# A change to a kernel

A Trainium2 kernel in raw Bass for eight cores. Each change is traced through the code before it is run; then its result is given, and at the end why.

## The inputs

From the reference program:

~~~python
kernel_name = 'mk_seq_preln_d1_jaxref_2048_6dfbfe'
def setup_inputs(seed: int = 0):
    np.random.seed(seed)
    _w = jnp.asarray
    def _L0_attn_setup():
        import jax, jax.numpy as jnp
        import numpy as np
        IN_FEATURES = 2048
        HEAD_NUM = 64
        D = IN_FEATURES // HEAD_NUM
        SCALE = float(np.sqrt(D))
        key = jax.random.key(seed)
        ks = jax.random.split(key, 9)
        F = IN_FEATURES
        x = jax.random.normal(ks[0], (4, 1024, F), dtype=jnp.float32)
        w = lambda k: jax.random.normal(k, (F, F), dtype=jnp.float32) * 0.02
        b = lambda k: jax.random.normal(k, (F,), dtype=jnp.float32) * 0.01
        return {'x': x, 'Wq': w(ks[1]), 'bq': b(ks[2]), 'Wk': w(ks[3]), 'bk': b(ks[4]), 'Wv': w(ks[5]), 'bv': b(ks[6]), 'Wo': w(ks[7]), 'bo': b(ks[8])}
    _L0_attn_in = _L0_attn_setup()
    def _L0_ffn_setup():
        import jax, jax.numpy as jnp
        import numpy as np
        DIM = 2048
        HID = 5632
        ZERO_POINT = 128.0
        def _qlinear(x, wq, scale):
            W = (wq.astype(jnp.float32) - ZERO_POINT) * scale[:, None]
            return jnp.einsum('bsd,hd->bsh', x, W)
        key = jax.random.key(seed)
        ks = jax.random.split(key, 7)
        B, S = (4, 2048)
        sg = jax.random.uniform(ks[1], (HID,)) * (0.02 / np.sqrt(DIM)) + 0.0001
        su = jax.random.uniform(ks[3], (HID,)) * (0.02 / np.sqrt(DIM)) + 0.0001
        sd = jax.random.uniform(ks[5], (DIM,)) * (0.02 / np.sqrt(HID)) + 0.0001
        return {'x': jax.random.normal(ks[0], (B, S, DIM), dtype=jnp.float32), 'wq_gate': jax.random.randint(ks[2], (HID, DIM), 0, 256, dtype=jnp.int32), 's_gate': sg, 'wq_up': jax.random.randint(ks[4], (HID, DIM), 0, 256, dtype=jnp.int32), 's_up': su, 'wq_down': jax.random.randint(ks[6], (DIM, HID), 0, 256, dtype=jnp.int32), 's_down': sd}
    _L0_ffn_in = _L0_ffn_setup()
    _d = {
        "L0_attn_x": _L0_attn_in["x"],
        "L0_attn_Wq": _L0_attn_in["Wq"],
        "L0_attn_bq": _L0_attn_in["bq"],
        "L0_attn_Wk": _L0_attn_in["Wk"],
        "L0_attn_bk": _L0_attn_in["bk"],
        "L0_attn_Wv": _L0_attn_in["Wv"],
        "L0_attn_bv": _L0_attn_in["bv"],
        "L0_attn_Wo": _L0_attn_in["Wo"],
        "L0_attn_bo": _L0_attn_in["bo"],
        "L0_ffn_wq_gate": _L0_ffn_in["wq_gate"],
        "L0_ffn_s_gate": _L0_ffn_in["s_gate"],
        "L0_ffn_wq_up": _L0_ffn_in["wq_up"],
        "L0_ffn_s_up": _L0_ffn_in["s_up"],
        "L0_ffn_wq_down": _L0_ffn_in["wq_down"],
        "L0_ffn_s_down": _L0_ffn_in["s_down"],
    }
    _x0 = _d["L0_attn_x"]
    _d["L0_attn_x"] = jax.random.normal(jax.random.fold_in(jax.random.key(seed), 1), (2, 4096, 2048), dtype=_x0.dtype)
    del _x0
    return _d
~~~

## The kernel

This version passes the check below. Parts that the changes do not touch are left out, as marked.

~~~python
import math
from contextlib import ExitStack
import numpy as np
import concourse.bass as bass
import concourse.mybir as mybir
from concourse.bass_utils import run_bass_kernel_spmd
F32 = mybir.dt.float32
BF16 = mybir.dt.bfloat16
I32 = mybir.dt.int32
AF = mybir.ActivationFunctionType
ALU = mybir.AluOpType
AX = mybir.AxisListType
D = 2048
HID = 5632
NP = 16
TB = 4096
TO = 1024
INVS = 1.0 / math.sqrt(32.0)
EPS = 1e-5
NHC = 44
GRP = 8
GROUPS = [list(range(g0, min(g0 + GRP, NHC))) for g0 in range(0, NHC, GRP)]
NB = [3, 3, 2, 2, 3, 3, 3, 2, 2, 3, 3, 3]
B0 = [sum(NB[:j]) for j in range(12)]
PIECE = [16, 16, 8, 8, 16, 16, 16, 8, 8, 16, 8, 8]
VISITS = [(ps // 2, ps % 2, j) for ps in range(2 * NP) for j in range(12)]
NVIS = len(VISITS)
AHEAD = 6
STAGE_A = {n: [] for n in range(33)}
for tg in range(7):
    STAGE_A[4 * tg + 4].append(("k", 0, tg))
    STAGE_A[4 * tg + 5].append(("v", 0, tg))
    if tg < 2:
        STAGE_A[4 * tg + 6].append(("q", 0, tg))
    elif tg < 5:
        STAGE_A[4 * tg + 6].append(("k", 1, tg - 2))
STAGE_A[19].append(("n", 0, 2))
STAGE_A[27].append(("n", 0, 0))
STAGE_A[32] = [("k", 0, 7), ("v", 0, 7), ("k", 1, 3), ("n", 0, 1), ("k", 1, 4), ("k", 1, 5)]
RING = [it for n in range(33) for it in STAGE_A[n]]
NA = len(RING)
RING += [it for p in range(1, NP)
         for it in [("k", p, g) for g in range(8)] + [("q", p, g) for g in range(2)] + [("v", p, g) for g in range(8)]
         if not (p == 1 and it[0] == "k" and it[2] < AHEAD)]
IDX = {it: r for r, it in enumerate(RING)}
NR = len(RING)
MADE = [sum(1 for it in RING[:r + 1] if it[0] != "n") for r in range(NR)]
V_NUM = {it: i for i, it in enumerate([it for it in RING if it[0] == "v"])}
PIECES = []
_r, _m = NA, 0
for _v in range(NVIS):
    if _r < NR:
        PIECES.append((_r, _m, _m + PIECE[_v % 12]))
        _m += PIECE[_v % 12]
        if _m == 16:
            _r, _m = _r + 1, 0
    else:
        PIECES.append(None)
assert _r == NR
def ends(v):
    return PIECES[v][0] if v >= 0 and PIECES[v] and PIECES[v][2] == 16 else None
UNIT_AT = {(0, 2): 0, (0, 7): 1, (1, 2): 2}
def unit_in(v):
    p, h, j = VISITS[v]
    return UNIT_AT.get((h, j)) if p < NP - 1 else None
UNITS = [sum(1 for v in range(V) if unit_in(v) is not None) for V in range(NVIS + 1)]
OUTS = {}
_o, _m = 0, 0
for _v in range(NVIS - 24, NVIS):
    if _o < 16:
        _m1 = min(15, _m + PIECE[_v % 12])
        OUTS[_v] = (_o, _m, _m1)
        _o, _m = (_o + 1, 0) if _m1 == 15 else (_o, _m1)
assert _o == 16
def scored(p, block):
    j = max(i for i in range(12) if B0[i] <= block)
    return (2 * p + 1) * 12 + j + 1
def build():
    nc = bass.Bass("TRN2", target_bir_lowering=False, dynamic_dma_scratch_size=2048)
    xb = nc.dram_tensor("xb", [TB, D], F32, kind="ExternalInput")
    wq = nc.dram_tensor("wq", [16, 128, D], F32, kind="ExternalInput")
    wk = nc.dram_tensor("wk", [16, 128, D], F32, kind="ExternalInput")
    wv = nc.dram_tensor("wv", [16, 128, D], F32, kind="ExternalInput")
    wo = nc.dram_tensor("wo", [2, 128, 8, D], F32, kind="ExternalInput")
    bq = nc.dram_tensor("bq", [128, 16], F32, kind="ExternalInput")
    bk = nc.dram_tensor("bk", [128, 16], F32, kind="ExternalInput")
    bv = nc.dram_tensor("bv", [128, 16], F32, kind="ExternalInput")
    bo = nc.dram_tensor("bo", [D], F32, kind="ExternalInput")
    wg = nc.dram_tensor("wg", [NHC, 128, D], I32, kind="ExternalInput")
    wu = nc.dram_tensor("wu", [NHC, 128, D], I32, kind="ExternalInput")
    wd = nc.dram_tensor("wd", [NHC, 128, D], I32, kind="ExternalInput")
    sg = nc.dram_tensor("sg", [128, NHC], F32, kind="ExternalInput")
    su = nc.dram_tensor("su", [128, NHC], F32, kind="ExternalInput")
    sd = nc.dram_tensor("sd", [D], F32, kind="ExternalInput")
    out = nc.dram_tensor("out", [TO, D], F32, kind="ExternalOutput")
    featsD = nc.dram_tensor("featsD", [16, 128, TO], BF16)
    woD = nc.dram_tensor("woD", [2, 128, 8, D], BF16)
    normD = nc.dram_tensor("normD", [NP, 128, 2], F32)
    off = [2176]
    def alloc(name, shape, dtype, at=None):
        a = off[0] if at is None else at
        t = nc.alloc_sbuf_tensor_at(name, shape, dtype, offset=a)
        if at is None:
            per = mybir.dt.size(dtype)
            for s in shape[1:]:
                per *= s
            off[0] = a + ((per + 31) // 32) * 32
        return t
# ... lines 109 to 129 left out
    L = 4736
    lnxT = alloc("lnxT", [128, 32 * D], BF16, at=L)
    S = L + 131072
# ... lines 133 to 138 left out
    wqb = alloc("wqb", [128, D], BF16, at=S + 45056)
    vt = [alloc("vt%d" % i, [128, 512], BF16, at=a) for i, a in enumerate((S + 49152, S + 50176))]
    sq = alloc("sq", [128, D], BF16, at=S + 51200)
    T = S + 55296
    ptA = [alloc("ptA0", [128, 1536], BF16, at=T), alloc("ptA1", [128, 1536], BF16, at=T + 3072)]
    ptB = [alloc("ptB0", [128, 1536], BF16, at=T + 6144), alloc("ptB1", [128, 1536], BF16, at=T + 9216)]
    acc = alloc("acc", [128, 6 * 512], F32, at=T + 12288)
    tot = alloc("tot", [128, 1024], F32, at=T + 24576)
# ... lines 147 to 153 left out
    xn = [alloc("xn0", [128, D], BF16, at=S + 28672), alloc("xn1", [128, D], BF16, at=T + 33792)]
    res = alloc("res", [128, 8 * D], F32, at=L)
    featsT = alloc("featsT", [128, 16 * TO], BF16, at=L + 65536)
    wob = [alloc("wob0", [128, 16 * TO], BF16, at=L + 98304), alloc("wob1", [128, 16 * TO], BF16, at=S)]
    wol = alloc("wol", [128, TO], BF16, at=S + 90112)
    bob = alloc("bob", [128, D], F32, at=S + 40960)
    ln2st = [alloc("ln2st0", [128, D], BF16, at=S + 73728), alloc("ln2st1", [128, D], BF16, at=S + 77824)]
    ln2xT = alloc("ln2xT", [128, 16 * TO], BF16, at=L + 98304)
    gub = alloc("gub", [128, GRP * TO], BF16, at=L + 65536)
    wdbA = alloc("wdbA", [128, 4 * D], BF16, at=L + 81920)
    wdbB = alloc("wdbB", [128, 4 * D], BF16, at=S)
    wgi = [alloc("wgi0", [128, D], I32, at=S + 32768), alloc("wgi1", [128, D], I32, at=S + 16384)]
    wui = [alloc("wui0", [128, D], I32, at=S + 65536), alloc("wui1", [128, D], I32, at=S + 24576)]
    wdi = alloc("wdi", [128, D], I32, at=S + 81920)
    wgb = alloc("wgb", [128, D], BF16, at=S + 49152)
    wub = alloc("wub", [128, D], BF16, at=S + 53248)
    sdb = alloc("sdb", [128, D], F32, at=S + 57344)
    gsil = alloc("gsil", [128, TO], BF16, at=S + 90112)
    assert S + 92160 <= 229344
    PSA = nc.alloc_psum_tensor("PSA", [128, 4096], F32)
    def bkf(b, n=1):
        return PSA[:, b * 512:(b + n) * 512]
    def bkb(b):
        return PSA[:, b * 512:(b + 1) * 512].bitcast(BF16)
    lnx = lnxT.ap().rearrange("p (t f) -> p t f", f=D)
    acc3 = acc.ap().rearrange("p (a s q) -> p a s q", s=3, q=512)
    tot2 = tot.ap().rearrange("p (a q) -> p a q", q=512)
    nb4 = nbc.ap().rearrange("p (i a r c) -> p c a i r", a=2, r=16, c=2)
    ln2v = ln2xT.ap().rearrange("p (f t) -> p f t", t=TO)
    ctx = ExitStack()
    def sem(name):
        return ctx.enter_context(nc.semaphore(name))
    g_set, d_set, v_set = sem("g_set"), sem("d_set"), sem("v_set")
    d_x = [sem("d_x%d" % i) for i in range(4)]
    v_st, s_sc, g_nx, t_tr, s_tr = sem("v_st"), sem("s_sc"), sem("g_nx"), sem("t_tr"), sem("s_tr")
    d_wk, d_wk1, d_wq, d_wv = sem("d_wk"), sem("d_wk1"), sem("d_wq"), sem("d_wv")
    t_pr, v_pr, s_pr, d_v = sem("t_pr"), sem("v_pr"), sem("s_pr"), [sem("d_v%d" % i) for i in range(3)]
    g_sq, t_n, v_n, v_km, d_nm, v_kq, s_bd, v_bd = (sem("g_sq"), sem("t_n"), sem("v_n"), sem("v_km"),
                                                    sem("d_nm"), sem("v_kq"), sem("s_bd"), sem("v_bd"))
    t_sa, t_sb, s_xa, s_xb, t_av = sem("t_sa"), sem("t_sb"), sem("s_xa"), sem("s_xb"), sem("t_av")
    v_sm, v_tot, t_dn, s_avs, s_ln, s_rd = (sem("v_sm"), sem("v_tot"), sem("t_dn"), sem("s_avs"),
                                            sem("s_ln"), sem("s_rd"))
    v_ft, d_ft = sem("v_ft"), [sem("d_ft0"), sem("d_ft1")]
    d_wc, d_res, d_fl, d_wo, d_bo, g_bo = (sem("d_wc"), [sem("d_res%d" % i) for i in range(8)],
                                           [sem("d_fl%d" % i) for i in range(3)],
                                           [sem("d_wo%d" % i) for i in range(3)], sem("d_bo"), sem("g_bo"))
    t_op, v_op, t_or, v_or, t_om, v_oe = (sem("t_op"), sem("v_op"), sem("t_or"), sem("v_or"), sem("t_om"),
                                          sem("v_oe"))
    d_sd, v_l2, s_l2, s_lx2, t_l2, s_l2c = (sem("d_sd"), sem("v_l2"), sem("s_l2"), sem("s_lx2"),
                                            sem("t_l2"), sem("s_l2c"))
    d_ff = [sem("d_ff0"), sem("d_ff1")]
    s_dg, s_du, v_dd, t_g, t_u, s_si, v_gu = (sem("s_dg"), sem("s_du"), sem("v_dd"), sem("t_g"),
                                              sem("t_u"), sem("s_si"), sem("v_gu"))
    t_dw, v_de, d_out = sem("t_dw"), sem("v_de"), sem("d_out")
    def weights(kind, p):
        return {"k": wk1 if p == 1 else wkb, "q": wqb, "v": wvb}[kind]
    def loaded(kind, p):
        if kind == "k":
            return (d_wk1, 16) if p == 1 else (d_wk, 16 * max(p, 1))
        return (d_wq if kind == "q" else d_wv), 16 * (p + 1)
    def copied(it):
        r = IDX[it]
        return (v_pr, r + 1) if r < NA else (s_pr, r + 1 - NA)
    def pool(g):
        for tile, val in ((identb[:, :], 0.0), (ones64[:, :], 1.0), (ones32[:, :], 0.0), (epst[:, :], EPS),
                          (n128[:, :], -128.0), (nmax[:, :], 0.0)):
            g.memset(tile, val).then_inc(g_set, 1)
        g.wait_ge(g_set, 6)
        g.affine_select(out=identb[:, :], in_=identb[:, :], compare_op=ALU.not_equal, fill=1.0, base=0,
                        pattern=[[-1, 128]], channel_multiplier=1).then_inc(g_set, 1)
        g.wait_ge(g_set, 7)
        g.memset(ones32[0:64, 0:16], 1.0).then_inc(g_set, 1)
        g.wait_ge(g_set, 8)
        g.memset(ones32[64:128, 16:32], 1.0).then_inc(g_set, 1)
        g.dma_start(out=wkb[:, :], in_=wk[0][:, :]).then_inc(d_wk, 16)
        g.dma_start(out=wvb[:, :], in_=wv[0][:, :]).then_inc(d_wv, 16)
        g.dma_start(out=wqb[:, :], in_=wq[0][:, :]).then_inc(d_wq, 16)
        g.dma_start(out=wk1[:, :], in_=wk[1][:, :]).then_inc(d_wk1, 16)
        def square(p, unit, i):
            if i == 0 and (p or unit != 2):
                g.wait_ge(t_n, 3 * p + unit if p else {0: 1, 1: 2}[unit])
            g.wait_ge(*copied(("q", p, i) if unit == 2 else ("k", p, 4 * unit + i)))
            src = qc[p % 2] if unit == 2 else kc[p % 2]
            c0 = i * 512 if unit == 2 else (4 * unit + i) * 512
            g.tensor_tensor(out=sq[:, i * 512:(i + 1) * 512], in0=src[:, c0:c0 + 512],
                            in1=src[:, c0:c0 + 512], op=ALU.mult).then_inc(g_sq, 1)
        for n in range(32):
            g.wait_ge(s_sc, 3 * n + 3)
            if n >= 2:
                g.wait_ge(t_tr, 2 * (n - 1))
            g.tensor_scalar(out=xn[n % 2][:, :], in0=xst[n % 4][:, :], scalar1=rstd[n % 2][:, :],
                            scalar2=shft[n % 2][:, :], op0=ALU.mult, op1=ALU.add).then_inc(g_nx, 1)
            if n == 15:
                square(0, 2, 0)
                square(0, 2, 1)
            if n == 19:
                g.wait_ge(t_pr, MADE[IDX[("q", 0, 1)]])
                g.dma_start(out=wqb[:, :], in_=wq[1][:, :]).then_inc(d_wq, 16)
            if n == 21:
                for i in range(4):
                    square(0, 0, i)
        for i in range(4):
            square(0, 1, i)
        g.wait_ge(t_pr, MADE[IDX[("v", 0, 7)]])
        g.dma_start(out=wvb[:, :], in_=wv[1][:, :]).then_inc(d_wv, 16)
        for V, (p, h, j) in enumerate(VISITS):
            ps = V // 12
            if h == 0 and p < NP - 1:
                if j in (0, 1):
                    square(p + 1, 0, 2 * j)
                    square(p + 1, 0, 2 * j + 1)
                elif j in (4, 5):
                    square(p + 1, 1, 2 * (j - 4))
                    square(p + 1, 1, 2 * (j - 4) + 1)
                elif j == 9:
                    square(p + 1, 2, 0)
                    square(p + 1, 2, 1)
                if j == 3 and p < NP - 2:
                    g.wait_ge(t_pr, MADE[IDX[("k", p + 1, 7)]])
                    g.dma_start(out=wkb[:, :], in_=wk[p + 2][:, :]).then_inc(d_wk, 16)
            if h == 1 and p < NP - 2:
                if j == 0:
                    g.wait_ge(t_pr, MADE[IDX[("q", p + 1, 1)]])
                    g.dma_start(out=wqb[:, :], in_=wq[p + 2][:, :]).then_inc(d_wq, 16)
                if j == 6:
                    g.wait_ge(t_pr, MADE[IDX[("v", p + 1, 7)]])
                    g.dma_start(out=wvb[:, :], in_=wv[p + 2][:, :]).then_inc(d_wv, 16)
            if h == 1 and j == 5:
                g.dma_start(out=woD[p // 8][:, p % 8, :], in_=wo[p // 8][:, p % 8, :]).then_inc(d_wc, 16)
            if p == NP - 2 and h == 1 and j == 5:
                g.wait_ge(t_pr, MADE[-1])
                g.dma_start(out=bob[:, :], in_=bo.ap().unsqueeze(0).partition_broadcast(128)).then_inc(d_bo, 16)
        g.wait_ge(d_bo, 16)
        for i in range(8):
            g.wait_ge(d_res[i], 16)
            g.tensor_tensor(out=res[:, i * D:(i + 1) * D], in0=res[:, i * D:(i + 1) * D], in1=bob[:, :],
                            op=ALU.add).then_inc(g_bo, 1)
        g.wait_ge(v_ft, 32)
        g.dma_start(out=sdb[:, :], in_=sd.ap().unsqueeze(0).partition_broadcast(128)).then_inc(d_sd, 16)
    def sync(e):
        e.dma_start(out=bqr[:, :], in_=bq[:, :]).then_inc(d_set, 16)
        e.dma_start(out=bks[:, :], in_=bk[:, :]).then_inc(d_set, 16)
        e.dma_start(out=bvs[:, :], in_=bv[:, :]).then_inc(d_set, 16)
        e.dma_start(out=sgc[:, :], in_=sg[:, :]).then_inc(d_set, 16)
        e.dma_start(out=suc[:, :], in_=su[:, :]).then_inc(d_set, 16)
        def values(it):
            _, p, tg = it
            n = V_NUM[it]
            e.wait_ge(*copied(it))
            if p >= 2 and tg == 0:
                e.wait_ge(t_av, 24 * (p - 1))
            if p == 1 and tg == 0:
                e.wait_ge(t_pr, MADE[IDX[("k", 1, 7)]])
            e.dma_start_transpose(out=vc[p % 2][:, tg * 512:(tg + 1) * 512].rearrange("p (c f) -> p c f", f=128),
                                  in_=vt[n % 3][:, :]).then_inc(d_v[n % 3], 16)
        def bound(p):
            e.wait_ge(v_km, p + 1)
            if p:
                e.wait_ge(v_n, 3 * p)
            e.dma_start(out=normD[p][:, :], in_=nmax[:, 2:4]).then_inc(d_nm, 16)
            e.wait_ge(d_nm, 32 * p + 16)
            e.dma_start(out=nbc[:, :], in_=normD[p].rearrange("r c -> (r c)").unsqueeze(0).partition_broadcast(128)
                        ).then_inc(d_nm, 16)
        for n in range(33):
            if n < 32:
                if n >= 4:
                    e.wait_ge(g_nx, n - 3)
                e.dma_start(out=xst[n % 4][:, :], in_=xb[n * 128:(n + 1) * 128, :]).then_inc(d_x[n % 4], 16)
            for it in STAGE_A[max(n - 6, 0)] if n < 32 else sum((STAGE_A[m] for m in range(26, 33)), []):
                if it[0] == "v":
                    values(it)
        bound(0)
        for V, (p, h, j) in enumerate(VISITS):
            r = ends(V - 1)
            if r is not None and RING[r][0] == "v":
                values(RING[r])
            if h == 1 and j == 4 and p < NP - 1:
                bound(p + 1)
            ps = V // 12
            if j == 6 and ps:
                q = ps - 1
                e.wait_ge(v_ft, ps)
                if q // 2 < NP - 1:
                    e.dma_start(out=featsD[q // 2][:, (q % 2) * 512:(q % 2 + 1) * 512],
                                in_=ft[q % 2][:, :]).then_inc(d_ft[q % 2], 16)
            if p == NP - 2 and h == 1 and j == 5:
                e.wait_ge(t_pr, MADE[-1])
                e.wait_ge(d_wc, 16 * 16)
                e.dma_start(out=wob[0][:, :], in_=woD[0].rearrange("r c x -> r (c x)")).then_inc(d_wo[0], 16)
            if p == NP - 2 and h == 1 and j == 7:
                e.wait_ge(d_ft[0], 16 * 15)
                for q in range(NP - 1):
                    e.dma_start(out=featsT[:, q * TO:q * TO + 512], in_=featsD[q][:, 0:512]).then_inc(d_fl[0], 16)
                for i in range(4):
                    e.dma_start(out=res[:, i * D:(i + 1) * D], in_=xb[i * 128:(i + 1) * 128, :]).then_inc(d_res[i], 16)
            if p == NP - 1 and h == 0:
                if j == 0:
# ... lines 351 to 354 left out
                if j == 7:
# ... lines 356 to 358 left out
                    for i in range(4, 8):
                        e.dma_start(out=res[:, i * D:(i + 1) * D], in_=xb[i * 128:(i + 1) * 128, :]).then_inc(d_res[i], 16)
                    e.dma_start(out=wol[:, :], in_=woD[0][:, 7, 1024:2048]).then_inc(d_wo[1], 16)
                    for c in (0, 8):
                        e.dma_start(out=wob[1][:, c * TO:(c + 4) * TO], in_=woD[1][:, c // 2:c // 2 + 2, :].rearrange(
                            "r c x -> r (c x)")).then_inc(d_wo[1], 16)
        e.wait_ge(t_av, NVIS)
        for c in (4, 12):
            e.dma_start(out=wob[1][:, c * TO:(c + 4) * TO], in_=woD[1][:, c // 2:c // 2 + 2, :].rearrange(
                "r c x -> r (c x)")).then_inc(d_wo[2], 16)
        e.wait_ge(v_ft, 32)
        e.wait_ge(g_bo, 8)
        for hc in range(NHC):
            if hc == 1:
# ... lines 373 to 382 left out
        for i in range(8):
            e.wait_ge(v_de, 16 * (len(GROUPS) - 1) + 2 * i + 2)
            e.dma_start(out=out[i * 128:(i + 1) * 128, :], in_=res[:, i * D:(i + 1) * D]).then_inc(d_out, 16)
        e.wait_ge(d_out, 16 * 8)
    def tensor(t):
        def group(r, m0, m1, bank):
            kind, p, tg = RING[r]
            w = weights(kind, p)
            for m in range(m0, m1):
                i = t.matmul(bkf(bank), w[:, m * 128:(m + 1) * 128],
                             lnx[:, 4 * tg:4 * tg + 4, m * 128:(m + 1) * 128], start=(m == 0), stop=(m == 15))
            if m1 == 16:
                i.then_inc(t_pr, 1)
        def unit(p, u, bank, done):
            n = 2 if u == 2 else 4
            for i in range(n):
                k = t.matmul(PSA[32 * i:32 * i + 32, bank * 512:(bank + 1) * 512], ones32[:, :],
                             sq[:, i * 512:(i + 1) * 512], start=True, stop=True)
            k.then_inc(done, 1)
# ... lines 402 to 404 left out
        for n in range(33):
# ... lines 406 to 415 left out
            for it in STAGE_A[n]:
                if r >= 4:
                    t.wait_ge(v_pr, r - 3)
                if it[0] == "n":
                    t.wait_ge(g_sq, squares[it[2]])
                    unit(0, it[2], 4 + r % 4, t_n)
                else:
                    kind, p, tg = it
                    t.wait_ge(*loaded(kind, p))
# ... lines 425 to 428 left out
        def weighted(V):
            p, h, j = VISITS[V]
            if j == 0 and V:
                t.wait_ge(s_avs, V // 12)
            if h == 0:
                for back in (2, 1, 0):
                    n = V_NUM[("v", p, (B0[j] + NB[j] - 1) // 4)] - back
                    if n >= 0:
                        t.wait_ge(d_v[n % 3], 16 * (n // 3 + 1))
            for s in range(NB[j]):
                b = B0[j] + s
                t.matmul(PSA[0:64, 3072:3584], vc[p % 2][:, b * 128:b * 128 + 64],
                         ptA[V % 2][:, s * 512:(s + 1) * 512], start=(b == 0), stop=(b == 31))
                k = t.matmul(PSA[64:128, 3072:3584], vc[p % 2][:, b * 128 + 64:(b + 1) * 128],
                             ptB[V % 2][:, s * 512:(s + 1) * 512], start=(b == 0), stop=(b == 31))
            k.then_inc(t_av, 1)
        def denominators(ps):
            t.wait_ge(v_tot, 2 * ps + 2)
            if ps:
                t.wait_ge(s_ln, ps)
            t.matmul(PSA[0:64, 1024:1536], ones64[:, :], tot[:, 0:512], start=True, stop=True)
            t.matmul(PSA[64:128, 1024:1536], ones64[:, :], tot[:, 512:1024], start=True, stop=True).then_inc(t_dn, 1)
        def out_part(o, m0, m1):
            tt, cb = o // 2, o % 2
            if m0 == 0:
                if o:
                    t.wait_ge(v_op, o)
                else:
                    t.wait_ge(*copied(RING[-1]))
                    t.wait_ge(d_wo[0], 16)
# ... lines 459 to 466 left out
            if m1 == NP - 1:
                k.then_inc(t_op, 1)
        for V, (p, h, j) in enumerate(VISITS):
            if V:
                t.wait_ge(s_xb, V)
            if j == 4 and V > 12:
                t.wait_ge(s_ln, V // 12)
            if j in (4, 9) and UNITS[V]:
                t.wait_ge(v_n, UNITS[V])
            if h == 0 and j == 0 and p:
                t.wait_ge(*copied(("q", p, 1)))
            for s in range(NB[j]):
                b = B0[j] + s
                ka = t.matmul(bkf(s), kc[p % 2][0:64, b * 128:(b + 1) * 128],
                              qc[p % 2][0:64, h * 512:(h + 1) * 512], start=True, stop=True)
                kb = t.matmul(bkf(3 + s), kc[p % 2][64:128, b * 128:(b + 1) * 128],
                              qc[p % 2][64:128, h * 512:(h + 1) * 512], start=True, stop=True)
                if s == NB[j] - 1:
                    ka.then_inc(t_sa, 1)
                    kb.then_inc(t_sb, 1)
# ... lines 487 to 500 left out
            if V in OUTS:
                out_part(*OUTS[V])
        t.wait_ge(s_xb, NVIS)
        weighted(NVIS - 1)
        denominators(2 * NP - 1)
        def turn(tt):
            t.wait_ge(s_lx2, tt + 1)
            for b in range(2):
                if tt:
                    t.wait_ge(s_l2c, 2 * tt - 1 + b)
                for i in range(8):
                    fi = 8 * b + i
                    k = t.transpose(bkb(6 + b)[:, i * 128:(i + 1) * 128],
                                    ln2st[tt % 2][:, fi * 128:(fi + 1) * 128], identb[:, :])
                k.then_inc(t_l2, 1)
        def last_pair(tt):
            if tt:
                t.wait_ge(v_or, tt)
            fi = NP - 1
            for nh in range(2):
                k = t.matmul(bkf(4 + nh), featsT[:, fi * TO + tt * 128:fi * TO + (tt + 1) * 128],
                             wol[:, nh * 512:(nh + 1) * 512], start=True, stop=True)
            k.then_inc(t_or, 1)
        def second_half(tt, quarters):
            for fi in quarters:
                for nh in range(2):
                    k = t.matmul(bkf(2 * (tt % 2) + nh), featsT[:, fi * TO + tt * 128:fi * TO + (tt + 1) * 128],
                                 wob[1][:, fi * TO + nh * 512:fi * TO + (nh + 1) * 512],
                                 start=(fi == 0), stop=(fi == 15))
            return k
# ... lines 531 to 549 left out
        for nh in range(2):
            if nh:
                turn(6)
                turn(7)
                t.wait_ge(s_l2c, 16)
            for w, s_w, dst, t_w in ((wgb, s_dg, 0, t_g), (wub, s_du, 2, t_u)):
                t.wait_ge(s_w, 1)
                if dst:
                    t.wait_ge(v_oe, 8)
                for fi in range(16):
                    k = t.matmul(bkf(dst + nh), w[:, fi * 128:(fi + 1) * 128],
                                 ln2xT[:, fi * TO + nh * 512:fi * TO + (nh + 1) * 512],
                                 start=(fi == 0), stop=(fi == 15))
                if nh:
                    k.then_inc(t_w, 1)
        for gi, grp in enumerate(GROUPS):
            for hc in grp:
                if hc == 0:
# ... lines 568 to 586 left out
            for it in range(16):
# ... lines 588 to 591 left out
                for jj in range(len(grp)):
                    wdbuf, wslot = (wdbA if jj < 4 else wdbB), (jj % 4) * D
                    for nh in range(2):
                        k = t.matmul(bkf(pb + nh), gub[:, jj * TO + qt * 128:jj * TO + (qt + 1) * 128],
# ... lines 596 to 598 left out
    def scalar(s):
        s.wait_ge(g_set, 9)
        def scale_and_shift(n, stats, done):
            i = n % 2
            s.wait_ge(stats, 6 * n + 6)
            s.activation(out=lnv[i][:, :], in_=mv[i][:, 1:2], func=AF.Ln, bias=epst[:, :],
                         scale=1.0).then_inc(done, 1)
            s.wait_ge(done, 3 * n + 1)
            s.activation(out=rstd[i][:, :], in_=lnv[i][:, :], func=AF.Exp, bias=0.0,
                         scale=-0.5).then_inc(done, 1)
            s.wait_ge(done, 3 * n + 2)
            s.activation(out=shft[i][:, :], in_=negm[i][:, :], func=AF.Identity, bias=0.0,
                         scale=rstd[i][:, :]).then_inc(done, 1)
        def turned(n):
            for b in range(2):
                s.wait_ge(t_tr, 2 * n + b + 1)
                s.copy(out=lnxT[:, n * D + b * 1024:n * D + (b + 1) * 1024],
                       in_=bkb(2 * (n % 2) + b)).then_inc(s_tr, 1)
# ... lines 617 to 623 left out
        def out_of(r):
            kind, p, tg = RING[r]
            s.wait_ge(t_pr, MADE[r])
            if kind == "k":
                if p >= 2:
                    s.wait_ge(t_sb, scored(p - 2, 4 * tg + 3))
                dst, bias, scale = kc[p % 2][:, tg * 512:(tg + 1) * 512], bks, 1.0
            elif kind == "q":
                if p >= 2:
                    s.wait_ge(t_sb, 24 * (p - 1))
                dst, bias, scale = qc[p % 2][:, tg * 512:(tg + 1) * 512], bqs, INVS
            else:
                n = V_NUM[RING[r]]
                s.wait_ge(d_v[n % 3], 16 * (n // 3))
                dst, bias, scale = vt[n % 3][:, :], bvs, 1.0
            s.activation(out=dst, in_=bkf(7), func=AF.Identity, bias=bias[:, p:p + 1],
                         scale=scale).then_inc(s_pr, 1)
        def bound(p):
            s.wait_ge(v_kq, 3 * p + 3)
            s.activation(out=kq[:, 6:8], in_=kq[:, 4:6], func=AF.Ln, bias=0.0, scale=1.0).then_inc(s_bd, 1)
            s.wait_ge(s_bd, 2 * p + 1)
            s.activation(out=kq[:, 6:8], in_=kq[:, 6:8], func=AF.Exp, bias=0.0, scale=0.5).then_inc(s_bd, 1)
        def reciprocals(ps):
            s.wait_ge(t_dn, ps + 1)
            if ps:
                s.wait_ge(v_ft, ps)
            s.activation(out=rden[:, :], in_=bkf(2), func=AF.Ln, bias=0.0, scale=1.0).then_inc(s_ln, 1)
            s.wait_ge(s_ln, ps + 1)
            s.activation(out=rden[:, :], in_=rden[:, :], func=AF.Exp, bias=0.0, scale=-1.0).then_inc(s_rd, 1)
        def features(ps):
            s.wait_ge(t_av, 12 * ps + 12)
            if ps:
                s.wait_ge(v_ft, ps)
            s.copy(out=avs[:, :], in_=bkf(6)).then_inc(s_avs, 1)
        bound(0)
        for V, (p, h, j) in enumerate(VISITS):
            if h == 0 and j == 0:
                s.wait_ge(v_bd, p + 1)
            r = ends(V - 1)
            if r is not None:
                out_of(r)
            if V >= 2:
                s.wait_ge(t_av, V - 1)
                s.wait_ge(v_sm, 2 * (V - 1))
            w = NB[j] * 512
            for half, (t_s, s_x, pt, bank) in enumerate(((t_sa, s_xa, ptA, 0), (t_sb, s_xb, ptB, 3))):
                s.wait_ge(t_s, V + 1)
                s.activation(out=pt[V % 2][:, 0:w], in_=PSA[:, bank * 512:bank * 512 + w], func=AF.Exp,
                             bias=biasP[p % 2][:, half:half + 1], scale=1.0).then_inc(s_x, 1)
            if j == 0 and V:
                features(V // 12 - 1)
            if j == 2 and V > 12:
                reciprocals(V // 12 - 1)
            if h == 1 and j == 8 and p < NP - 1:
                bound(p + 1)
        features(2 * NP - 1)
        reciprocals(2 * NP - 1)
        def gate_weights(hc):
            s.wait_ge(d_ff[hc % 2], 48 * (hc // 2 + 1))
            if hc:
                s.wait_ge(t_g, hc)
            s.activation(out=wgb[:, :], in_=wgi[hc % 2][:, :], func=AF.Identity, bias=n128[:, :],
                         scale=1.0).then_inc(s_dg, 1)
        def up_weights(hc):
            if hc:
                s.wait_ge(t_u, hc)
            s.activation(out=wub[:, :], in_=wui[hc % 2][:, :], func=AF.Identity, bias=n128[:, :],
                         scale=1.0).then_inc(s_du, 1)
        gate_weights(0)
        up_weights(0)
        def turned_again(tt):
            for b in range(2):
                s.wait_ge(t_l2, 2 * tt + b + 1)
                s.copy(out=ln2v[:, 8 * b:8 * b + 8, tt * 128:(tt + 1) * 128],
                       in_=bkb(6 + b).rearrange("p (f t) -> p f t", t=128)).then_inc(s_l2c, 1)
        for tt in range(8):
            if tt >= 2:
                s.wait_ge(s_lx2, tt - 1)
            scale_and_shift(tt, v_l2, s_l2)
            s.wait_ge(s_l2, 3 * tt + 3)
            if tt >= 2:
                s.wait_ge(t_l2, 2 * (tt - 1))
            s.activation(out=ln2st[tt % 2][:, :], in_=res[:, tt * D:(tt + 1) * D], func=AF.Identity,
                         bias=shft[tt % 2][:, :], scale=rstd[tt % 2][:, :]).then_inc(s_lx2, 1)
            if tt:
                turned_again(tt - 1)
        turned_again(7)
        def silu(hc):
            s.wait_ge(t_g, hc + 1)
            if hc:
                s.wait_ge(v_gu, hc)
            s.activation(out=gsil[:, :], in_=bkf(0, 2), func=AF.Silu, bias=0.0,
                         scale=sgc[:, hc:hc + 1]).then_inc(s_si, 1)
# ... lines 717 to 721 left out
    def vector(v):
        v.wait_ge(d_set, 80)
        v.tensor_scalar(out=bqs[:, :], in0=bqr[:, :], scalar1=INVS, scalar2=0.0, op0=ALU.mult,
                        op1=ALU.add).then_inc(v_set, 1)
        v.wait_ge(v_set, 1)
        def statistics(n, src, done, ones):
            i = n % 2
            if n >= 2:
                v.wait_ge(ones, 3 * (n - 1))
            for c in range(4):
                v.bn_stats(out=stat[i][:, 6 * c:6 * c + 6], in_=src[:, 512 * c:512 * (c + 1)]).then_inc(done, 1)
            v.wait_ge(done, 6 * n + 4)
            v.bn_aggr(out=mv[i][:, :], in_=stat[i][:, :]).then_inc(done, 1)
            v.wait_ge(done, 6 * n + 5)
            v.tensor_scalar(out=negm[i][:, :], in0=mv[i][:, 0:1], scalar1=-1.0, scalar2=0.0, op0=ALU.mult,
                            op1=ALU.add).then_inc(done, 1)
        def out_of(r, bank):
            kind, p, tg = RING[r]
            v.wait_ge(t_pr, MADE[r])
            if kind == "k":
                v.tensor_scalar(out=kc[p % 2][:, tg * 512:(tg + 1) * 512], in0=bkf(bank), scalar1=1.0,
                                scalar2=bks[:, p:p + 1], op0=ALU.mult, op1=ALU.add).then_inc(v_pr, 1)
            elif kind == "q":
                v.tensor_scalar(out=qc[p % 2][:, tg * 512:(tg + 1) * 512], in0=bkf(bank), scalar1=INVS,
                                scalar2=bqs[:, p:p + 1], op0=ALU.mult, op1=ALU.add).then_inc(v_pr, 1)
            else:
                n = V_NUM[RING[r]]
                if n >= 3:
                    v.wait_ge(d_v[n % 3], 16 * (n // 3))
                v.tensor_scalar(out=vt[n % 3][:, :], in0=bkf(bank), scalar1=1.0, scalar2=bvs[:, p:p + 1],
                                op0=ALU.mult, op1=ALU.add).then_inc(v_pr, 1)
        def maxima(p, u, bank, count, done):
            rows = slice(0, 64) if u == 2 else slice(0, 128)
            v.wait_ge(t_n, count)
            if p and u == 0:
                v.wait_ge(d_nm, 32 * p)
            v.reduce_max(out=nmax[rows, {0: 0, 1: 1, 2: 2}[u]:{0: 1, 1: 2, 2: 3}[u]],
                         in_=PSA[rows, bank * 512:(bank + 1) * 512], axis=AX.X).then_inc(done, 1)
        def key_maximum(p, own, count):
            v.wait_ge(own, count)
            v.tensor_max(nmax[:, 3:4], nmax[:, 0:1], nmax[:, 1:2]).then_inc(v_km, 1)
        def product(p):
            v.wait_ge(d_nm, 32 * p + 32)
            if p:
                v.wait_ge(s_bd, 2 * p)
            v.reduce_max(out=kq[:, 0:2], in_=nb4[:, 0, :, 0:2, 0], axis=AX.X).then_inc(v_kq, 1)
            v.reduce_max(out=kq[:, 2:4], in_=nb4[:, 1, :, 0:4, 0], axis=AX.X).then_inc(v_kq, 1)
            v.wait_ge(v_kq, 3 * p + 2)
            v.tensor_mul(kq[:, 4:6], kq[:, 0:2], kq[:, 2:4]).then_inc(v_kq, 1)
        def negative(p):
            v.wait_ge(s_bd, 2 * p + 2)
            v.tensor_scalar(out=biasP[p % 2][:, :], in0=kq[:, 6:8], scalar1=1.0, scalar2=-1.0, op0=ALU.add,
                            op1=ALU.mult).then_inc(v_bd, 1)
        r = 0
        for n in range(33):
            if n < 32:
                v.wait_ge(d_x[n % 4], 16 * (n // 4 + 1))
                statistics(n, xst[n % 4], v_st, s_sc)
            for it in STAGE_A[max(n - 3, 0)] if n < 32 else sum((STAGE_A[m] for m in range(29, 33)), []):
                if it[0] == "n":
                    maxima(0, it[2], 4 + r % 4, {2: 1, 0: 2, 1: 3}[it[2]], v_pr)
                    if it[2] == 1:
                        key_maximum(0, v_pr, r + 1)
                else:
                    out_of(r, 4 + r % 4)
                r += 1
        product(0)
        negative(0)
        def total(ps):
            if ps:
                v.wait_ge(t_dn, ps)
            v.wait_ge(v_sm, 24 * ps + 24)
            v.tensor_tensor(out=tot2, in0=acc3[:, :, 0, :], in1=acc3[:, :, 1, :], op=ALU.add).then_inc(v_tot, 1)
            v.wait_ge(v_tot, 2 * ps + 1)
            v.tensor_tensor(out=tot2, in0=tot2, in1=acc3[:, :, 2, :], op=ALU.add).then_inc(v_tot, 1)
        def feature(ps):
            p, h = ps // 2, ps % 2
            v.wait_ge(s_avs, ps + 1)
            v.wait_ge(s_rd, ps + 1)
            if p < NP - 1:
                dst = ft[h][:, :]
                if p:
                    v.wait_ge(d_ft[h], 16 * p)
            else:
                dst = featsT[:, p * TO + h * 512:p * TO + (h + 1) * 512]
                v.wait_ge(t_pr, MADE[-1])
            v.tensor_tensor(out=dst, in0=avs[:, :], in1=rden[:, :], op=ALU.mult).then_inc(v_ft, 1)
        def out_part(o):
            tile = res[:, (o // 2) * D + (o % 2) * 512:(o // 2) * D + (o % 2 + 1) * 512]
            v.wait_ge(t_op, o + 1)
            v.wait_ge(g_bo, o // 2 + 1)
            v.scalar_tensor_tensor(out=tile, in0=bkf(7), scalar=0.0, in1=tile, op0=ALU.add,
                                   op1=ALU.add).then_inc(v_op, 1)
        for V, (p, h, j) in enumerate(VISITS):
            if V - 1 in OUTS and OUTS[V - 1][2] == NP - 1:
                out_part(OUTS[V - 1][0])
            u = unit_in(V - 1) if V else None
            if u is not None:
                maxima(p + 1, u, 5, 3 * (p + 1) + u + 1, v_n)
                if u == 1:
                    key_maximum(p + 1, v_n, UNITS[V])
            if j == 0 and V:
                total(V // 12 - 1)
            if h == 1 and j == 7 and p < NP - 1:
                product(p + 1)
            if h == 1 and j == 9 and p < NP - 1:
                negative(p + 1)
            if j == 4 and V > 12:
                feature(V // 12 - 1)
            w = NB[j] * 512
            for half, (s_x, pt) in enumerate(((s_xa, ptA), (s_xb, ptB))):
                v.wait_ge(s_x, V + 1)
                dst = acc[:, half * 1536:half * 1536 + w]
                src = pt[V % 2][:, 0:w]
                if j == 0:
                    if V and half == 0:
                        v.wait_ge(v_tot, V // 6)
                    v.tensor_copy(out=dst, in_=src).then_inc(v_sm, 1)
                else:
                    v.wait_ge(v_sm, 2 * V + half - 1)
                    v.tensor_tensor(out=dst, in0=dst, in1=src, op=ALU.add).then_inc(v_sm, 1)
        total(2 * NP - 1)
        feature(2 * NP - 1)
        for tt in range(8):
            for t_o, n, bank, done in ((t_or, tt, 4, v_or), (t_om, tt, 2 * (tt % 2), v_oe)):
                hf = 0 if done is v_or else 1
                tile = res[:, tt * D + hf * 1024:tt * D + (hf + 1) * 1024]
                v.wait_ge(t_o, n + 1)
                v.scalar_tensor_tensor(out=tile, in0=bkf(bank, 2), scalar=0.0, in1=tile,
                                       op0=ALU.add, op1=ALU.add).then_inc(done, 1)
            v.wait_ge(v_or, tt + 1)
            v.wait_ge(v_oe, tt + 1)
            statistics(tt, res[:, tt * D:(tt + 1) * D], v_l2, s_l2)
        v.wait_ge(d_sd, 16)
        for gi, grp in enumerate(GROUPS):
            for jj, hc in enumerate(grp):
                v.wait_ge(d_ff[hc % 2], 48 * (hc // 2 + 1))
                if gi:
                    v.wait_ge(t_dw, 16 * gi)
                else:
                    v.wait_ge(t_om, 8)
                v.scalar_tensor_tensor(out=(wdbA if jj < 4 else wdbB)[:, (jj % 4) * D:(jj % 4 + 1) * D],
                                       in0=wdi[:, :], scalar=-128.0, in1=sdb[:, :], op0=ALU.add,
                                       op1=ALU.mult).then_inc(v_dd, 1)
                v.wait_ge(t_u, hc + 1)
                v.wait_ge(s_si, hc + 1)
                v.scalar_tensor_tensor(out=gub[:, jj * TO:(jj + 1) * TO], in0=bkf(2, 2),
                                       scalar=suc[:, hc:hc + 1], in1=gsil[:, :], op0=ALU.mult,
                                       op1=ALU.mult).then_inc(v_gu, 1)
            for it in range(16):
                qt, fh, pb = it // 2, it % 2, 4 + 2 * (it % 2)
                tile = res[:, qt * D + fh * 1024:qt * D + (fh + 1) * 1024]
                v.wait_ge(t_dw, gi * 16 + it + 1)
                if gi:
                    v.wait_ge(v_de, 16 * gi)
                v.scalar_tensor_tensor(out=tile, in0=bkf(pb, 2), scalar=0.0, in1=tile,
                                       op0=ALU.add, op1=ALU.add).then_inc(v_de, 1)
    with nc.Block() as blk:
        blk.gpsimd(pool)
# ... lines 881 to 886 left out
def prep_inputs(L0_attn_x, L0_attn_Wq, L0_attn_bq, L0_attn_Wk, L0_attn_bk,
# ... lines 888 to 892 left out
    def by_row(w, n, dt):
        return c(np.asarray(w, dt).reshape(16, 128, n, 128).transpose(2, 1, 0, 3).reshape(n, 128, D))
    def columns(b, n):
        return c(np.asarray(b, np.float32).reshape(n, 128).T)
    shared = {
        "wq": by_row(L0_attn_Wq, 16, np.float32), "wk": by_row(L0_attn_Wk, 16, np.float32),
        "wv": by_row(L0_attn_Wv, 16, np.float32),
        "wo": c(np.asarray(L0_attn_Wo, np.float32).reshape(16, 128, 2, 1024).transpose(2, 1, 0, 3)
                .reshape(2, 128, 8, D)),
        "bq": columns(L0_attn_bq, 16), "bk": columns(L0_attn_bk, 16), "bv": columns(L0_attn_bv, 16),
# ... lines 903 to 916 left out
def kernel(**inputs):
    in_maps = prep_inputs(**inputs)
    nc = build()
    res = run_bass_kernel_spmd(nc, in_maps, core_ids=list(range(8)))
    outs = [np.asarray(res.results[i]["out"], dtype=np.float32) for i in range(8)]
    return np.concatenate(outs, axis=0).reshape(2, TB, D)
~~~

## The check

Each version is built for the chip and then run in the instruction-level simulator with its race detector on. The run must end, and the outputs must be finite and agree with the reference within bounds. A version can fail by a data race, a semaphore race, a deadlock, NaN or inf, wrong values, a read of memory that it has not written, or a refusal by the build. The simulator fills memory that was never written with NaN and refuses most reads of bytes that still belong to an earlier tile.

## Change 1, to the kernel above

~~~diff
--- before.py
+++ after.py
@@ -64,6 +64,7 @@
     p, h, j = VISITS[v]
     return UNIT_AT.get((h, j)) if p < NP - 1 else None
 UNITS = [sum(1 for v in range(V) if unit_in(v) is not None) for V in range(NVIS + 1)]
+P_ADDS = [2 * sum(1 for _, _, j in VISITS[:v] if NB[j] == 3) for v in range(NVIS + 1)]
 OUTS = {}
 _o, _m = 0, 0
 for _v in range(NVIS - 24, NVIS):
@@ -191,6 +192,7 @@
     g_sq, t_n, v_n, v_km, d_nm, v_kq, s_bd, v_bd = (sem("g_sq"), sem("t_n"), sem("v_n"), sem("v_km"),
                                                     sem("d_nm"), sem("v_kq"), sem("s_bd"), sem("v_bd"))
     t_sa, t_sb, s_xa, s_xb, t_av = sem("t_sa"), sem("t_sb"), sem("s_xa"), sem("s_xb"), sem("t_av")
+    g_sm = sem("g_sm")
     v_sm, v_tot, t_dn, s_avs, s_ln, s_rd = (sem("v_sm"), sem("v_tot"), sem("t_dn"), sem("s_avs"),
                                             sem("s_ln"), sem("s_rd"))
     v_ft, d_ft = sem("v_ft"), [sem("d_ft0"), sem("d_ft1")]
@@ -278,16 +280,30 @@
                 if j == 6:
                     g.wait_ge(t_pr, MADE[IDX[("v", p + 1, 7)]])
                     g.dma_start(out=wvb[:, :], in_=wv[p + 2][:, :]).then_inc(d_wv, 16)
-            if h == 1 and j == 5:
+            if h == 1 and j == 5 and p == 0:
+                g.dma_start(out=woD[1][:, 7, :], in_=wo[1][:, 7, :]).then_inc(d_wc, 16)
+            if h == 1 and j == 5 and p < NP - 1:
                 g.dma_start(out=woD[p // 8][:, p % 8, :], in_=wo[p // 8][:, p % 8, :]).then_inc(d_wc, 16)
             if p == NP - 2 and h == 1 and j == 5:
                 g.wait_ge(t_pr, MADE[-1])
                 g.dma_start(out=bob[:, :], in_=bo.ap().unsqueeze(0).partition_broadcast(128)).then_inc(d_bo, 16)
-        g.wait_ge(d_bo, 16)
-        for i in range(8):
-            g.wait_ge(d_res[i], 16)
-            g.tensor_tensor(out=res[:, i * D:(i + 1) * D], in0=res[:, i * D:(i + 1) * D], in1=bob[:, :],
-                            op=ALU.add).then_inc(g_bo, 1)
+            if NB[j] == 3:
+                for half, (s_x, pt) in enumerate(((s_xa, ptA), (s_xb, ptB))):
+                    g.wait_ge(s_x, V + 1)
+                    src, dst = pt[V % 2][:, 1024:1536], acc3[:, half, 2, :]
+                    if j == 0:
+                        if V:
+                            g.wait_ge(v_tot, V // 6)
+                        g.tensor_copy(out=dst, in_=src).then_inc(g_sm, 1)
+                    else:
+                        g.wait_ge(g_sm, P_ADDS[V] + half - 1)
+                        g.tensor_tensor(out=dst, in0=dst, in1=src, op=ALU.add).then_inc(g_sm, 1)
+            if p == NP - 1 and (12 * h + j) % 2 and 12 * h + j < 16:
+                i = (12 * h + j) // 2
+                g.wait_ge(d_bo, 16)
+                g.wait_ge(d_res[i], 16)
+                g.tensor_tensor(out=res[:, i * D:(i + 1) * D], in0=res[:, i * D:(i + 1) * D], in1=bob[:, :],
+                                op=ALU.add).then_inc(g_bo, 1)
         g.wait_ge(v_ft, 32)
         g.dma_start(out=sdb[:, :], in_=sd.ap().unsqueeze(0).partition_broadcast(128)).then_inc(d_sd, 16)
     def sync(e):
@@ -665,6 +681,7 @@
             if V >= 2:
                 s.wait_ge(t_av, V - 1)
                 s.wait_ge(v_sm, 2 * (V - 1))
+                s.wait_ge(g_sm, P_ADDS[V - 1])
             w = NB[j] * 512
             for half, (t_s, s_x, pt, bank) in enumerate(((t_sa, s_xa, ptA, 0), (t_sb, s_xb, ptB, 3))):
                 s.wait_ge(t_s, V + 1)
@@ -793,6 +810,7 @@
             v.wait_ge(v_sm, 24 * ps + 24)
             v.tensor_tensor(out=tot2, in0=acc3[:, :, 0, :], in1=acc3[:, :, 1, :], op=ALU.add).then_inc(v_tot, 1)
             v.wait_ge(v_tot, 2 * ps + 1)
+            v.wait_ge(g_sm, P_ADDS[12 * ps + 12])
             v.tensor_tensor(out=tot2, in0=tot2, in1=acc3[:, :, 2, :], op=ALU.add).then_inc(v_tot, 1)
         def feature(ps):
             p, h = ps // 2, ps % 2
@@ -828,7 +846,7 @@
                 negative(p + 1)
             if j == 4 and V > 12:
                 feature(V // 12 - 1)
-            w = NB[j] * 512
+            w = 1024
             for half, (s_x, pt) in enumerate(((s_xa, ptA), (s_xb, ptB))):
                 v.wait_ge(s_x, V + 1)
                 dst = acc[:, half * 1536:half * 1536 + w]
~~~

### Trace

1. The hunks in order.
 - `P_ADDS[v]`: the count of `g_sm` increments before visit v.
 - `g_sm`: a new semaphore.
 - pool: the `woD[1][:, 7, :]` copy moves from pair 15 to pair 0. The `bob` adds move into the visits of pair 15. Slot 2 of `acc3` (`pt[...][:, 1024:1536]`) is accumulated here.
 - scalar: a wait on `g_sm` before `pt[V % 2]` is rewritten.
 - `total`: a wait on `g_sm` before slot 2 is read.
 - vector: `w = 1024` on all visits.

2. Counts. `NB` is 3 at j = 0, 1, 4, 5, 6, 9, 10, 11, which is 8 visits and 16 increments per pass of 12. So `P_ADDS[1]` = 2, `P_ADDS[2]` = `P_ADDS[4]` = 4, `P_ADDS[12]` = 16 and `P_ADDS[384]` = 512. The pool issues two increments exactly where `NB[j] == 3`, which matches. The largest index, `12 * 31 + 12` = 384, lies inside `range(NVIS + 1)`.

3. Coverage of `acc`. Half 0 occupies elements 0..1535 and half 1 occupies 1536..3071. The vector writes `half * 1536` plus 0..1023, which are slots 0 and 1. The pool writes slot 2 from elements 1024..1535 of `pt`. At NB = 2 the old width was already 1024. The scalar fills `0:w` with w = 1536 at the NB = 3 visits, so the pool reads only elements written in that same visit. Is slot 2 initialised? j = 0 has NB 3, and the pool's `tensor_copy` writes it there.

4. The pool's own chain. At V = 1, half 0 waits for 1 (copy of half 0) and half 1 for 2. At V = 4, `P_ADDS` = 4 gives waits 3 and 4, the two adds of visit 1. At V = 383, `P_ADDS` = 510 gives 509 and 510. Could half 1's completion stand in for half 0's? By the Trainium skill (GPSIMD Engine Reference), each core finishes its share of one instruction before the next, and completion needs all eight cores. So the earlier instruction completes first. Each add also reads only its own core's partitions.

5. Reuse of `pt[V % 2]`. The scalar at V waits `P_ADDS[V - 1]`, which covers visits 0..V-2, including the last pool reader of that buffer. At V = 2 that is 2 and at V = 3 it is 4. The pool reads after `g.wait_ge(s_x, V + 1)`, after visit V's exponentials. Both directions hold.

6. Reuse of slot 2. At V = 12 the pool copy waits `v_tot` >= 2, both adds of `total(0)`. The second of those waits `g_sm` 16, every pool add of that pass. At V = 372 the wait is 62 = 2 * 31. `total(31)` waits 512. So the copy follows the read, and the read follows the adds.

7. Can the newly paced pool deadlock? The scalar at V now needs pool visit V-2, so each older pool wait must be met early. Each pass makes 144/16 = 9 groups, 18 per pair. The order within a pair is k6 (visit 0), k7 (1), q0 (2, 3), q1 (4), v0 (5) up to v7 (14, 15), then k0..k5 of the next pair (16..23).
 - Squares at j = 0, 1 need k0..k3, made in the previous pair.
 - At j = 4 they need k4, k5; k5 ends at visit 23 and is copied at the scalar's j = 0.
 - At j = 5 they need k6, k7, copied by scalar visit 2.
 - At j = 9 they need q0, q1, copied by scalar visit 5.
 The `t_n` waits at j = 4 and 9 need units 0 and 1. `UNIT_AT` places these at visits 2 and 7, whose squares come from pool visits 0, 1 and 4, 5. All lie behind the pool.

8. The pool's DMA waits. j = 3 needs k7 (visit 1), visit 12 needs q1 (visit 4) and visit 18 needs v7 (visit 15). At pair 14, h 1, j 5 the wait is for `MADE[-1]`. From NA there are 15 * 18 - 6 = 264 groups, which is 29 passes plus 3 groups, ending at visit 348 + 3 = 351, before 353. No cycle shows here.

9. The `d_wc` total. Pair 0 issues two copies and pairs 1..14 one each, 16 in all, meeting `e.wait_ge(d_wc, 16 * 16)`. The moved slice equals `p // 8 = 1, p % 8 = 7` of pair 15, so every row is covered once. Sync's wait at (14, 1, 5) is met by the pool's issue there, ahead of its own `MADE[-1]` wait. Had the copy stayed in pair 15, the paced pool could not have run ahead to it; the move removes that hazard.

10. Bias adds. Local visits 1, 3, 5, 7, 9, 11, 13, 15 give i = 0..7, each once and in order, so `g_bo` reaches 8. Vector `out_part(o)` comes one visit after output part o ends:
 - o = 0 at visit 1 needs `g_bo` 1
 - o = 2 at visit 4 needs 2
 - o = 4 at visit 6 needs 3
 - o = 6 at visit 9 needs 4
 - o = 8 at visit 12 needs 5
 - o = 10 at visit 14 needs 6
 - o = 12 at visit 17 needs 7
 - o = 14 at visit 19 needs 8
 The pool supplies these at visits 1, 3, 5, 7, 9, 11, 13, 15.

11. The tightest case is visit 1. The vector waits for the pool, and the pool first waits `s_xb` 362. Scalar visit 361 needs vector and pool work only through 359, and the tensor's scores of 361. Those scores precede `out_part(1)`, whose `v_op` wait needs the vector. No cycle forms.

12. `d_res`. Tiles 0..3 are issued by sync at (14, 1, 7), after `d_ft[0]` reaches 240. The store behind that follows `feature(28)` at j = 4 of the same pass. Tiles 4..7 are issued at (15, 0, 7), while the pool needs tile 4 at local visit 9. The engines can reach scalar visit 10 before needing that pool add. Sync's j = 6 wait, `v_ft` 30, comes from vector visit 4. Lines 351 to 354 and 356 to 358, which may hold further waits, are left out and stay unjudged. The moved adds keep `d_bo` and `d_res[i]`, and the loop's removal drops no other wait.

13. Later owners of the bytes. `sdb` starts at T + 2048 and covers parts of `ptA` and `ptB`. `wui[0]` at T + 10240 covers part of `ptB1` and part of `acc`. Both loads follow `v_ft` 32, which follows `total(31)` and hence all 512 pool increments. The `ln2st` writes in the `acc` region follow vector statistics issued after that total.

14. Legality. All pool operands are SBUF, so the PSUM ban on GpSimd does not apply. `acc3[:, half, 2, :]` is a [128, 512] pattern like `src`. Mixed bf16 and fp32 operands: the Trainium skill does not say they are barred, and it lists `tensor_copy` and `tensor_tensor` for this engine. The shared port with VectorE costs time only.

15. Weighing. No printed line yields a race or an uninitialised byte. The riskiest new access is the pool's read of `pt[V % 2][:, 1024:1536]` against the scalar's rewrite, closed by `s.wait_ge(g_sm, P_ADDS[V - 1])`. What remains is the unprinted sync waits before tile 4. The version is expected to pass.

Verdict before the run: it passes the check (chance of passing: 88 in 100).

### Result

The version passed the check. It also gave the right result on a Trainium2 chip.

## Why change 1 passed

A near version deadlocked:

~~~text
DeadlockException: Deadlock detected!
simulate(): machine quiescent with 5 timeline(s) still parked — deadlock:
  Core 0: PE waits for SP, SP waits for PL, PL waits for ACT, ACT waits for PE.
  Core 0: PE is stuck at I-14062 (EventSemaphore, just before kernel.py:478): d_wo0 (Sem157) is 0 and must be >= 16. SP I-2746 (DMACopy, kernel.py:356) would add 16, but comes 1 instruction after I-2745, where SP is stuck.
  Core 0: SP is stuck at I-2745 (EventSemaphore, just before kernel.py:356): d_wc (Sem145) is 240 and must be >= 256. PL I-2238 (DMACopy, kernel.py:284) would add 16, but comes 84 instructions after I-2154, where PL is stuck.
[cut]
~~~

From that version to this one:

~~~diff
--- before.py
+++ after.py
@@ -281,5 +281,7 @@
                     g.wait_ge(t_pr, MADE[IDX[("v", p + 1, 7)]])
                     g.dma_start(out=wvb[:, :], in_=wv[p + 2][:, :]).then_inc(d_wv, 16)
-            if h == 1 and j == 5:
+            if h == 1 and j == 5 and p == 0:
+                g.dma_start(out=woD[1][:, 7, :], in_=wo[1][:, 7, :]).then_inc(d_wc, 16)
+            if h == 1 and j == 5 and p < NP - 1:
                 g.dma_start(out=woD[p // 8][:, p % 8, :], in_=wo[p // 8][:, p % 8, :]).then_inc(d_wc, 16)
             if p == NP - 2 and h == 1 and j == 5:
~~~

The change was most likely to break at the pool's new pacing. `g.wait_ge(s_x, V + 1)` ties the pool to ACT's current visit, so a DMA queued late in pool order can no longer be issued early. Sync needs all 16 `woD` copies at pair 14 (`e.wait_ge(d_wc, 16 * 16)`) before it loads `wob[0]`.

The near version left the sixteenth copy at pair 15, h 1, j 5 (visit 377). Its message fits. `d_wc` is 240, the 15 copies of pairs 0 to 14. PE waits for `d_wo0`, and SP, due to start that load, waits for 256. The pool stands 84 instructions before the missing copy, waiting for ACT. ACT waits for PE. PE is likely at the first `out_part`, visit 360, so the pool's wait is likely `s_x` 362; the message names neither.

The new line `g.dma_start(out=woD[1][:, 7, :], in_=wo[1][:, 7, :])` at p == 0 issues that copy early. With `p < NP - 1` each row is still copied once, and 256 is reached by the issue at pair 14. The kernel before the change had no `s_x` wait in the pool, so the pool could run ahead to pair 15. The rule comes from the code and the message: a queue blocked on a wait issues nothing behind it.

The trace in hindsight. The forecast was right. Step 9 decided it: it counts the 16 copies against `e.wait_ge(d_wc, 16 * 16)` and names the hazard that the near version hit.

Step 7 is too wide in one place: "made in the previous pair". For pair 1, k0 to k5 come from `STAGE_A` (`("k", 1, tg - 2)` and the list at 32), and `not (p == 1 and it[0] == "k" and it[2] < AHEAD)` keeps them out of the later ring. Those groups exist even earlier, so the conclusion stands.

Step 12 left open the unprinted sync waits before tile 4, and step 14 the mixed dtypes on the pool. The pass settles both for this kernel, and the correct chip run agrees.

To carry over. When a queue that also issues DMAs gains waits on another engine's progress, list the DMAs behind those waits and check whether any consumer needs one of them before that progress can happen. Count the semaphore total that would be reached by then.
